# Mixed self-attention, cross-attention and product-key expert retrieval for eight sequences

A Trainium2 kernel in raw Bass, and a series of changes to it. Each change is traced through the code, then its result is given.

The kernel runs self-attention with six scaled dot-product, six cosine and four hyperbolic heads, then cross-attention over a context of 750 positions, and then a normalised product-key expert layer. In the attention part each engine has its own instruction stream, and those of TensorE, VectorE, ScalarE and GpSimd each have a loop of eight passes, one per sequence. TensorE forms projections, transposes and scores in PSUM, VectorE and ScalarE copy them out and do the softmax work, and GpSimd does rotary sums, powers and part of the hyperbolic arithmetic in SBUF. Semaphores order the engines: `Steps.at(b, n)` gives the count due at step `n` of pass `b`. On VectorE explicit `drain` calls separate a write from a later read by the same engine.

## The inputs

The reference program's inputs, by name, type and shape:

~~~text
x: float32 [8, 224, 512]
ctx_1024: float32 [8, 750, 512]
mask_1x1xSxS2_fk0: float32 [1, 1, 224, 750]
L0_attn_qkv_w: float32 [1536, 512]
L0_attn_proj_w: float32 [512, 512]
L0_attn_proj_b: float32 [512]
L0_attn_curvature: float32 [1, 4, 1, 1]
L0_xattn_Wq: float32 [512, 512]
L0_xattn_bq: float32 [512]
L0_xattn_Wk: float32 [512, 512]
L0_xattn_bk: float32 [512]
L0_xattn_Wv: float32 [512, 512]
L0_xattn_bv: float32 [512]
L0_xattn_Wo: float32 [512, 512]
L0_xattn_bo: float32 [512]
L0_ffn_w_q: float32 [512, 2048]
L0_ffn_bn_gamma: float32 [2048]
L0_ffn_bn_beta: float32 [2048]
L0_ffn_keys: float32 [8, 128, 2, 128]
L0_ffn_down_embed: float32 [16384, 512]
L0_ffn_up_embed: float32 [16384, 512]
~~~

## The kernel

This version passes the check below. Parts that the changes do not touch are left out, as marked.

~~~python
from contextlib import ExitStack
import concourse.bass as bass
from concourse import mybir
F32 = mybir.dt.float32
U32 = mybir.dt.uint32
ALU = mybir.AluOpType
ACT = mybir.ActivationFunctionType
AX_X = mybir.AxisListType.X
B, S, D = 8, 224, 512
SC = 750
H, HD = 16, 32
N_SDPA, N_HYP, N_COS = 6, 4, 6
N_DOT = N_SDPA + N_COS
HEADS = (*range(N_SDPA), *range(N_SDPA + N_HYP, H), *range(N_SDPA, N_SDPA + N_HYP))
P = 128
KC = D // P
TT = 112
NT = S // TT
CT, NC = 125, SC // 125
HC = SC // 2
HB = 3 * TT
NU = NT * H
HYW = TT + S
LN_EPS = 1e-5
NEG = -3.0e38
SQRT_HD = float(HD) ** 0.5
def spread(ap, axis, n):
    ap = ap.unsqueeze(axis)
    shape = list(ap.shape)
    shape[axis] = n
    return ap.to_broadcast(shape)
class Steps:
    def __init__(self, sem, per):
        self.sem, self.per = sem, per
    def at(self, b, n):
        return b * self.per + n
def self_units():
    return ([(t, h) for t in range(NT) for h in range(N_DOT)]
            + [(t, h) for t in range(NT) for h in range(N_DOT, H)])
UNITS = self_units()
N_SDOT = NT * N_DOT
V_SELF, V_FROM = 4, 4
ROOT_AT, LN_AT = 8, 13
RECIP_AT = 16
def build_attention(nc, a, x2_dram):
    with ExitStack() as ctx:
        def sb(name, shape, dt=F32):
            return ctx.enter_context(nc.sbuf_tensor(name, shape, dt))
        def psum(name, shape):
            return ctx.enter_context(nc.psum_tensor(name, shape, F32))
        def sem(name):
            return ctx.enter_context(nc.semaphore(name))
        def steps(name, per):
            return Steps(sem(name), per)
        w_qkv = sb("w_qkv", [P, KC, 3 * D])
        w_proj = sb("w_proj", [P, KC, D])
        w_q = sb("w_q", [P, KC, D])
        w_k = sb("w_k", [P, KC, D])
        w_v = sb("w_v", [P, KC, D])
        w_o = sb("w_o", [P, KC, D])
        proj_b = sb("proj_b", [P, D])
        bv = sb("bv", [P, D])
        bo = sb("bo", [P, D])
        bq = sb("bq", [P, KC])
        bk = sb("bk", [P, KC])
        rot_cos = sb("rot_cos", [TT, NT, HD])
        rot_sin = sb("rot_sin", [TT, NT, HD])
        curv = sb("curv", [P, N_HYP])
        mask = sb("mask", [TT, NT, SC])
        mask_bias = sb("mask_bias", [TT, NT, SC])
        ident = sb("ident", [P, P])
        causal = sb("causal", [TT, HYW])
        minus_half = sb("minus_half", [TT, NT])
        neg_curv = sb("neg_curv", [P, N_HYP])
        inv_curv = sb("inv_curv", [P, N_HYP])
        root_inv_curv = sb("root_inv_curv", [P, N_HYP])
        norm_add = sb("norm_add", [TT, N_COS + N_HYP])
        factor = sb("factor", [TT, 2 * NT, H])
        x_in = sb("x_in", [TT, NT, D])
        ctx_t = sb("ctx_t", [P, KC, SC])
        k_t = sb("k_t", [P, KC, SC])
        v_c = sb("v_c", [CT, NC, D])
        x_b = sb("x_b", [TT, NT, D])
        x_n = sb("x_n", [TT, NT, D])
        act_t = sb("act_t", [P, KC, S])
        stats = sb("stats", [TT, NT, 6])
        mean_var = sb("mean_var", [TT, NT, 2])
        var_eps = sb("var_eps", [TT, NT])
        rstd = sb("rstd", [TT, NT])
        qk = sb("qk", [TT, 2 * NT, D + P])
        sums = sb("sums", [TT, 2 * NT, N_COS + N_HYP])
        norms = sb("norms", [TT, 2 * NT, N_COS + N_HYP])
        v_s = sb("v_s", [TT, NT, D])
        keys_t = sb("keys_t", [P, KC + 1, S])
# ... lines 95 to 115 left out
        def hyp_part(blocks, t, hh):
            return blocks[:, t:2 * t + 1, hh * TT:(hh + 1) * TT]
        def by_tile(ap):
            return ap.rearrange("p (k n) -> p k n", n=TT)
# ... lines 120 to 137 left out
        qkv_done = steps("qkv_done", 3 * NT)
        rot_parts = steps("rot_parts", 2 * NT)
        rot_ready = steps("rot_ready", 2 * NT)
        vs_ready = steps("vs_ready", NT)
        sq_ready = steps("sq_ready", 2 * NT)
        sq_used = steps("sq_used", 2 * NT)
        sums_ready = steps("sums_ready", 1)
        norms_ready = steps("norms_ready", 1)
        qk_scaled = steps("qk_scaled", 2 * NT)
        qk_tr = steps("qk_tr", 3 * NT)
# ... lines 148 to 156 left out
        hyp_scaled = steps("hyp_scaled", 1)
        s_done = steps("s_done", N_SDOT)
        s_shifted = steps("s_shifted", NU)
        p_ready = steps("p_ready", NU)
# ... lines 161 to 182 left out
        def out_t(t, h):
            return ps_o[t][HD * (h % 4):HD * (h % 4 + 1), (h // 4) * TT:(h // 4 + 1) * TT]
# ... lines 185 to 187 left out
        def batch_of(view, b):
            return view[bass.ds(b, 1)].rearrange("o p t d -> (o p) t d")
# ... lines 190 to 192 left out
            def weight(dst, src, loaded):
                sp.dma_start(dst[:], src.rearrange("(c p) n -> p c n", p=P)).then_inc(loaded, 16)
# ... lines 195 to 207 left out
        def _(pe):
            def k_group(b, g, n):
                c, part = g // 2, g % 2
                for kc in range(KC):
                    mm = nc.tensor.matmul(bank[n % 4][:, 0:HC], w_k[:, kc, c * P:(c + 1) * P],
                                          ctx_t[:, kc, part * HC:(part + 1) * HC],
                                          start=(kc == 0), stop=(kc == KC - 1))
                mm.then_inc(k_done.sem, 1)
            def act_transpose(b, t):
                for c in range(KC):
                    mm = nc.tensor.transpose(ps_t[t][:, c * TT:(c + 1) * TT], x_n[:, t, c * P:(c + 1) * P],
                                             ident[0:TT, 0:TT])
                mm.then_inc(act_tr.sem, 1)
            def spread_sums(b, k):
                pe.wait_ge(inv_ready.sem, inv_ready.at(b, k + 1))
                for t in range(NT):
                    for c in range(KC):
                        mm = nc.tensor.matmul(ps_t[t][:, c * TT:(c + 1) * TT], head_rows[:, t * KC + c, :], inv_sum[:],
                                              start=True, stop=True)
                    mm.then_inc(inv_spread_done.sem, 1)
            def project(out, w, t, done):
                for kc in range(KC):
                    mm = nc.tensor.matmul(out[0:TT, :], act_t[:, kc, t * TT:(t + 1) * TT], w[:, kc, :],
                                          start=(kc == 0), stop=(kc == KC - 1))
                mm.then_inc(done.sem, 1)
# ... lines 233 to 245 left out
            with pe.Fori(0, B) as b:
                pe.wait_ge(ctx_loaded.sem, ctx_loaded.at(b, 16))
                for g in range(4):
                    k_group(b, g, g)
                for t in range(NT):
                    pe.wait_ge(xn_ready.sem, xn_ready.at(b, t + 1))
                    act_transpose(b, t)
                pe.wait_ge(w_qkv_in, 16)
                for j in range(3 * NT):
                    t, part = j // 3, j % 3
                    if part == 0:
                        pe.wait_ge(act_ready.sem, act_ready.at(b, t + 1))
                    if j < 4:
                        pe.wait_ge(k_ready.sem, k_ready.at(b, j + 1))
                    else:
                        pe.wait_ge(rot_parts.sem, rot_parts.at(b, j - 3))
                    for kc in range(KC):
                        mm = nc.tensor.matmul(bank[j % 4][0:TT, :], act_t[:, kc, t * TT:(t + 1) * TT],
                                              w_qkv[:, kc, part * D:(part + 1) * D],
                                              start=(kc == 0), stop=(kc == KC - 1))
                    mm.then_inc(qkv_done.sem, 1)
                for g, last in zip(range(4, 7), ((vs_ready, 1), (rot_parts, 3), (rot_parts, 4))):
                    pe.wait_ge(last[0].sem, last[0].at(b, last[1]))
                    k_group(b, g, g + 2)
                for g in range(3 * NT):
                    t, r = g // 3, g % 3
                    if g == 3:
                        pe.wait_ge(vs_ready.sem, vs_ready.at(b, 2))
                        k_group(b, 7, 9)
                    pe.wait_ge(qk_scaled.sem, qk_scaled.at(b, 2 * t + min(r, 1) + 1))
                    if g >= 2:
                        t0, r0 = (g - 2) // 3, (g - 2) % 3
                        if r0 == 1:
                            pe.wait_ge(k_turned.sem, k_turned.at(b, t0 + 1))
                        else:
                            pe.wait_ge(q_turned.sem, q_turned.at(b, 2 * t0 + r0 // 2 + 1))
                    for c in range(KC if r < 2 else 2):
                        src = qk[:, 2 * t + r, c * P:(c + 1) * P] if r < 2 else qk[:, 2 * t + c, D:D + P]
                        mm = nc.tensor.transpose(ps_t[g % 2][:, c * TT:(c + 1) * TT], src, ident[0:TT, 0:TT])
                    mm.then_inc(qk_tr.sem, 1)
                pe.wait_ge(q_turned.sem, q_turned.at(b, 2 * NT))
                pe.wait_ge(k_turned.sem, k_turned.at(b, NT))
                pe.wait_ge(k_ready.sem, k_ready.at(b, 2 * KC))
                for g in range(N_HYP * NT):
                    t, hh = g // N_HYP, g % N_HYP
                    nk = (t + 1) * TT
                    if g >= N_HYP:
                        pe.wait_ge(arg_ready.sem, arg_ready.at(b, g - N_HYP + 1))
                    for c in (KC - 1, KC):
# ... lines 295 to 315 left out
                def weigh(u):
                    t, h = UNITS[u]
                    pe.wait_ge(pt_ready.sem, pt_ready.at(b, u + 1))
                    for j in range(t + 1):
                        mm = nc.tensor.matmul(out_t(t, h), v_s[:, j, h * HD:(h + 1) * HD],
                                              prob_t[0:TT, u % 2, j * TT:(j + 1) * TT], start=(j == 0), stop=(j == t))
                    mm.then_inc(pv_done.sem, 1)
                pe.wait_ge(vs_ready.sem, vs_ready.at(b, NT))
                pe.wait_ge(weights_in, 16 * 4)
                for u in range(NU + 4):
                    if u < N_SDOT:
                        scores(u)
                    if 3 <= u < NU + 3:
                        turn(u - 3)
                    if V_FROM <= u < V_FROM + KC * V_SELF:
                        v_step(b, u - V_FROM)
                    if u >= 4:
                        weigh(u - 4)
                pe.wait_ge(p_ready.sem, p_ready.at(b, NU))
                nc.tensor.transpose(ps_t[0][0:NU, 0:TT], row_sum[:], ident[0:TT, 0:TT]).then_inc(sum_tr.sem, 1)
                for m in range(KC * V_SELF, KC * min(NC, V_SELF + 1)):
                    v_step(b, m)
                spread_sums(b, 0)
                for t in range(NT):
                    pe.wait_ge(act_ready.sem, act_ready.at(b, NT + t + 1))
                    project(ps_o[t], w_proj, t, proj_done)
                for m in range(KC * (V_SELF + 1), KC * NC):
                    v_step(b, m)
                for t in range(NT):
# ... lines 345 to 353 left out
                def cross_scores(u):
                    t, h = u // H, u % H
                    if u >= 2:
                        pe.wait_ge(cs_masked.sem, cs_masked.at(b, u - 1))
                    for part in range(2):
                        mm = nc.tensor.matmul(ps_s[u % 2][0:TT, part, 0:HC], q_m[:, h, t * TT:(t + 1) * TT],
                                              k_t[:, h // 4, part * HC:(part + 1) * HC], start=True, stop=True)
                    mm.then_inc(cs_done.sem, 1)
# ... lines 362 to 380 left out
                for ready in q2_ready:
                    pe.wait_ge(ready.sem, ready.at(b, KC // 2))
                for u in range(NU + 3):
                    if u < NU:
                        cross_scores(u)
                    if 2 <= u < NU + 2:
                        cross_turn(u - 2)
                    if u >= 3:
                        cross_weigh(u - 3)
                nc.tensor.transpose(ps_t[0][0:NU, 0:TT], row_sum[:], ident[0:TT, 0:TT]).then_inc(sum_tr.sem, 1)
                spread_sums(b, 1)
                for t in range(NT):
                    pe.wait_ge(act_ready.sem, act_ready.at(b, 3 * NT + t + 1))
                    project(ps_o[t], w_o, t, proj_done)
        @block.vector
        def _(dve):
            dve.wait_ge(tables_in, 16 * 9)
            nc.vector.tensor_scalar(mask_bias[:], mask[:], -1.0, 1.0, ALU.mult, ALU.add)
            nc.vector.memset(factor[:], 1.0)
            nc.vector.memset(qk[:], 0.0)
            nc.vector.memset(minus_half[:], -0.5)
            nc.vector.memset(norm_add[:], 0.0)
            nc.vector.tensor_scalar(neg_curv[:], curv[:], -1.0, None, ALU.mult)
            nc.vector.reciprocal(inv_curv[:], curv[:])
            nc.vector.drain()
            nc.vector.tensor_scalar(mask_bias[:], mask_bias[:], -1.0e10, None, ALU.mult)
            nc.vector.tensor_copy(norm_add[:, N_COS:], inv_curv[0:TT, :])
            nc.vector.memset(factor[:, 0:2 * NT:2, 0:N_SDPA], 1.0 / SQRT_HD)
            nc.vector.drain().then_inc(consts, 1)
            def norm(b, src, k):
                for t in range(NT):
                    nc.vector.bn_stats(stats[:, t, :], src[:, t, :])
                nc.vector.drain()
                for t in range(NT):
                    nc.vector.bn_aggr(mean_var[:, t, :], stats[:, t, :])
                nc.vector.drain()
                nc.vector.tensor_scalar(var_eps[:], mean_var[:, :, 1], LN_EPS, None, ALU.add)\
                    .then_inc(var_ready.sem, 1)
                dve.wait_ge(rstd_ready.sem, rstd_ready.at(b, k + 1))
                for t in range(NT):
                    nc.vector.tensor_scalar(x_n[:, t, :], src[:, t, :], mean_var[:, t, 0:1], rstd[:, t:t + 1],
                                            ALU.subtract, ALU.mult).then_inc(xn_ready.sem, 1)
            def act_out(b, k, t):
                dve.wait_ge(act_tr.sem, act_tr.at(b, NT * k + t + 1))
                nc.vector.tensor_copy(act_t[:, :, t * TT:(t + 1) * TT],
                                      ps_t[t][:, 0:KC * TT].rearrange("p (c n) -> p c n", c=KC))\
                    .then_inc(act_ready.sem, 1)
            def v_out(b, j):
                dve.wait_ge(v_done.sem, v_done.at(b, j + 1))
                nc.vector.tensor_tensor(v_c[:, j, :], bank[2 + j % 2][0:CT, :], bv[0:CT, :], ALU.add)\
                    .then_inc(v_ready.sem, 1)
            def inverses(b, k):
                dve.wait_ge(sum_tr.sem, sum_tr.at(b, k + 1))
                nc.vector.reciprocal(inv_sum[:], ps_t[0][0:NU, 0:TT]).then_inc(inv_ready.sem, 1)
# ... lines 435 to 444 left out
            with dve.Fori(0, B) as b:
# ... lines 446 to 449 left out
                for r in range(2 * NT):
# ... lines 451 to 460 left out
                    for s in range(2):
                        last = nc.vector.tensor_tensor(parts[:, :, s, :], src[:, :, 1 - s, :],
                                                       spread(rot_sin[:, t, s * HD // 2:(s + 1) * HD // 2], 1, H),
                                                       ALU.mult)
                    last.then_inc(rot_parts.sem, 1)
                for r in range(2 * NT):
                    dve.wait_ge(sq_ready.sem, sq_ready.at(b, r + 1))
                    nc.vector.tensor_reduce(sums[:, r, :], squares[:, r % 2, :].rearrange("p (h d) -> p h d", d=HD),
                                            AX_X, ALU.add).then_inc(sq_used.sem, 1)
                nc.vector.drain()
                nc.vector.tensor_tensor(sums[:], sums[:], spread(norm_add[:], 1, 2 * NT), ALU.add)\
                    .then_inc(sums_ready.sem, 1)
                dve.wait_ge(norms_ready.sem, norms_ready.at(b, 1))
                nc.vector.tensor_scalar(sums[:, :, 0:N_COS], norms[:, :, 0:N_COS], 1e-12, None, ALU.max)
                times = qk[:, :, D:].rearrange("p r (h d) -> p r h d", d=HD)
                nc.vector.tensor_copy(times[:, 0:2 * NT:2, :, 0], norms[:, 0:2 * NT:2, N_COS:])
                nc.vector.tensor_scalar(times[:, 1:2 * NT:2, :, 0], norms[:, 1:2 * NT:2, N_COS:], -1.0, None, ALU.mult)
                nc.vector.drain()
                nc.vector.reciprocal(factor[:, :, N_SDPA:N_DOT], sums[:, :, 0:N_COS])
                nc.vector.drain()
                nc.vector.tensor_scalar(factor[:, 0:2 * NT:2, N_SDPA:N_DOT], factor[:, 0:2 * NT:2, N_SDPA:N_DOT],
# ... lines 482 to 499 left out
                def shift(u):
                    t, h = UNITS[u]
                    nk, off = (t + 1) * TT, t * TT
                    if u < N_SDOT:
                        dve.wait_ge(s_done.sem, s_done.at(b, u + 1))
                        src = by_tile(bank[u % 2][0:TT, 0:nk])
                    else:
                        src = hyp_part(hyp, t, h - N_DOT)
                    if u >= 3:
                        dve.wait_ge(p_ready.sem, p_ready.at(b, u - 2))
                    dve.sem_inc(passed_dve, 1)
                    nc.vector.tensor_tensor_reduce(by_tile(neg_s[:, u % 3, 0:nk]), src,
                                                   by_tile(causal[:, off:off + nk]), -1.0, 3.4e38,
                                                   ALU.add, ALU.min, neg_max[:, u:u + 1]).then_inc(s_shifted.sem, 1)
                def turned(u):
                    t, h = UNITS[u]
                    nk = (t + 1) * TT
                    dve.wait_ge(p_tr.sem, p_tr.at(b, u + 1))
                    if u >= 2:
                        dve.wait_ge(pv_done.sem, pv_done.at(b, u - 1))
                    nc.vector.tensor_copy(prob_t[0:TT, u % 2, 0:nk], ps_t[u % 2][0:TT, 0:nk])\
                        .then_inc(pt_ready.sem, 1)
                for u in range(NU + 3):
                    if u == 7:
                        dve.wait_ge(arg1_ready.sem, arg1_ready.at(b, 1))
                        nc.vector.scalar_tensor_tensor(hyp, arg, -1.0, hyp, ALU.add, ALU.mult)\
                            .then_inc(hyp_sq_ready.sem, 1)
                    if RECIP_AT <= u < RECIP_AT + 6:
                        i = u - RECIP_AT
                        if i == 0:
                            dve.wait_ge(hyp_scaled.sem, hyp_scaled.at(b, 1))
                        part = hyp[:, i // 2, (i % 2) * 2 * TT:(i % 2 + 1) * 2 * TT]
                        nc.vector.reciprocal(part, part)
                        if i % 2 == 1:
                            nc.vector.drain()
                    if u >= V_FROM + KC + 1 and (u - V_FROM - 1) % KC == 0 and (u - V_FROM - 1) // KC <= V_SELF:
                        v_out(b, (u - V_FROM - 1) // KC - 1)
                    if u < NU:
                        shift(u)
                    if u >= 3:
                        turned(u - 3)
                dve.wait_ge(pv_done.sem, pv_done.at(b, NU))
                inverses(b, 0)
                if V_SELF < NC:
                    v_out(b, V_SELF)
                outputs(b, 0)
                dve.wait_ge(xb_ready.sem, xb_ready.at(b, 1))
                dve.wait_ge(x2_stored.sem, x2_stored.at(b, 16))
                for t in range(NT):
# ... lines 549 to 552 left out
                norm(b, x1, 1)
                for j in range(V_SELF + 1, NC):
                    v_out(b, j)
                for t in range(NT):
                    act_out(b, 1, t)
                for c in range(1, KC, 2):
                    dve.wait_ge(q2_done.sem, q2_done.at(b, c + 1))
                    for i in range(4):
                        rows = slice(HD * i, HD * (i + 1))
                        last = nc.vector.tensor_scalar(q_m[rows, 4 * c + i, :], bank[c][rows, 0:S], bq[rows, c:c + 1],
                                                       None, ALU.add)
                    last.then_inc(q2_ready[1].sem, 1)
                def masked(u):
                    t = u // H
# ... lines 567 to 573 left out
                def shifted(u):
                    t = u // H
                    dve.wait_ge(cs_masked.sem, cs_masked.at(b, u + 1))
                    dve.sem_inc(passed_dve, 1)
                    nc.vector.tensor_tensor_reduce(neg_s[:, u % 3, :], neg_s[:, u % 3, :], mask_bias[:, t, :], -1.0, 3.4e38,
                                                   ALU.add, ALU.min, neg_max[:, u:u + 1]).then_inc(cs_shifted.sem, 1)
# ... lines 580 to 590 left out
        def _(act):
# ... lines 592 to 594 left out
                             (bk, a["bk"]), (bq, a["bq"]),
                             (proj_b, a["proj_b"].partition_broadcast(P)), (bv, a["bv"].partition_broadcast(P)),
                             (bo, a["bo"].partition_broadcast(P))):
                act.dma_start(dst[:], src).then_inc(tables_in, 16)
            act.sem_inc(x2_stored.sem, 16)
            act.wait_ge(consts, 1)
            nc.scalar.activation(root_inv_curv[:], inv_curv[:], ACT.Sqrt)
            def k_out(b, g, n):
                act.wait_ge(k_done.sem, k_done.at(b, g + 1))
                c, part = g // 2, g % 2
                nc.scalar.activation(k_t[:, c, part * HC:(part + 1) * HC], bank[n % 4][:, 0:HC], ACT.Identity,
                                     bias=bk[:, c:c + 1]).then_inc(k_ready.sem, 1)
            nc.scalar.drain().then_inc(consts, 1)
            with act.Fori(0, B) as b:
                for g in range(4):
                    k_out(b, g, g)
                for t in range(NT):
                    j = 3 * t + 2
                    act.wait_ge(qkv_done.sem, qkv_done.at(b, j + 1))
                    nc.scalar.copy(v_s[:, t, :], bank[j % 4][0:TT, :]).then_inc(vs_ready.sem, 1)
                k_out(b, 4, 6)
                act.wait_ge(sums_ready.sem, sums_ready.at(b, 1))
                nc.scalar.activation(norms[:], sums[:], ACT.Sqrt).then_inc(norms_ready.sem, 1)
                for g in range(5, 7):
                    k_out(b, g, g + 2)
                for g in range(3 * NT):
                    t, r = g // 3, g % 3
                    if r == 1:
                        continue
                    if g == 3:
                        k_out(b, 7, 9)
                    act.wait_ge(qk_tr.sem, qk_tr.at(b, g + 1))
                    cols = slice(t * TT, (t + 1) * TT)
                    for i in range(4):
                        rows = slice(HD * i, HD * (i + 1))
                        dst = q_m[rows, i:H:4, cols] if r == 0 else q_m[rows, H + i:H + i + 1, cols]
                        n = KC if r == 0 else 1
                        last = nc.scalar.copy(dst, ps_t[g % 2][rows, 0:n * TT].rearrange("p (c n) -> p c n", n=TT))
                    if r == 2:
                        last = nc.scalar.copy(keys_t[:, KC, cols], ps_t[g % 2][:, TT:2 * TT])
                    last.then_inc(q_turned.sem, 1)
                for u in range(NU):
                    t, h = UNITS[u]
                    nk = (t + 1) * TT
                    if u == ROOT_AT:
                        act.wait_ge(hyp_sq_ready.sem, hyp_sq_ready.at(b, 1))
                        nc.scalar.activation(hyp, hyp, ACT.Sqrt).then_inc(hyp_root_ready.sem, 1)
                    if u == LN_AT:
                        act.wait_ge(hyp_sum_ready.sem, hyp_sum_ready.at(b, 1))
                        nc.scalar.activation(hyp, hyp, ACT.Ln).then_inc(hyp_ln_ready.sem, 1)
                    act.wait_ge(s_shifted.sem, s_shifted.at(b, u + 1))
# ... lines 646 to 650 left out
                for c in range(0, KC, 2):
                    act.wait_ge(q2_done.sem, q2_done.at(b, c + 1))
                    for i in range(4):
                        rows = slice(HD * i, HD * (i + 1))
                        last = nc.scalar.activation(q_m[rows, 4 * c + i, :], bank[c][rows, 0:S], ACT.Identity,
                                                    bias=bq[rows, c:c + 1])
                    last.then_inc(q2_ready[0].sem, 1)
                def cross_exp(u):
                    act.wait_ge(cs_shifted.sem, cs_shifted.at(b, u + 1))
                    if u >= 3:
                        act.wait_ge(cp_tr.sem, cp_tr.at(b, 2 * u - 4))
                    nc.scalar.activation(prob[:, u % 3, :], neg_s[:, u % 3, :], ACT.Exp, bias=neg_max[:, u:u + 1],
                                         scale=-1.0, accum_out=row_sum[:, u:u + 1]).then_inc(cp_ready.sem, 1)
                def cross_turned(u):
                    for i in range(2):
                        act.wait_ge(cp_tr.sem, cp_tr.at(b, 2 * u + i + 1))
                        if u >= 2 and i == 0:
                            act.wait_ge(cpv_done.sem, cpv_done.at(b, u - 1))
                        nc.scalar.copy(prob_t[0:CT, u % 2, i * HB:(i + 1) * HB], ps_t[i][0:CT, 0:HB])\
                            .then_inc(cpt_ready.sem, 1)
# ... lines 671 to 677 left out
            act.wait_ge(x2_stored.sem, 16 * (B + 1))
        @block.gpsimd
        def _(pool):
            nc.gpsimd.memset(ident[:], 0.0)
            nc.gpsimd.memset(head_rows[:], 0.0)
            nc.gpsimd.memset(q_m[:], 0.0)
            nc.gpsimd.memset(causal[:], 0.0).then_inc(pool_consts, 1)
            pool.wait_ge(pool_consts, 1)
            nc.gpsimd.affine_select(out=ident[:], in_=ident[:], compare_op=ALU.not_equal, fill=1.0, base=0,
                                    pattern=[[-1, P]], channel_multiplier=1).then_inc(pool_consts, 1)
            nc.gpsimd.affine_select(out=head_rows[:].rearrange("r k (g d) -> r k g d", d=HD),
                                    in_=head_rows[:].rearrange("r k (g d) -> r k g d", d=HD),
                                    compare_op=ALU.not_equal, fill=1.0, base=0,
                                    pattern=[[-4, NT * KC], [-1, 4], [0, HD]], channel_multiplier=1)
            nc.gpsimd.affine_select(out=causal[:, 0:TT], in_=causal[:, 0:TT], compare_op=ALU.is_ge, fill=NEG, base=0,
                                    pattern=[[-1, TT]], channel_multiplier=1)
            nc.gpsimd.affine_select(out=causal[:, TT:], in_=causal[:, TT:], compare_op=ALU.is_ge, fill=NEG, base=TT,
                                    pattern=[[-1, S]], channel_multiplier=1).then_inc(pool_consts, 1)
            pool.wait_ge(consts, 2)
            with pool.Fori(0, B) as b:
                def root(k):
                    pool.wait_ge(var_ready.sem, var_ready.at(b, k + 1))
                    nc.gpsimd.tensor_tensor(rstd[:], var_eps[:], minus_half[:], ALU.pow).then_inc(rstd_ready.sem, 1)
                root(0)
                nc.gpsimd.tensor_tensor(x_b[:], x_in[:], spread(proj_b[0:TT, :], 1, NT), ALU.add)\
                    .then_inc(xb_ready.sem, 1)
                for r in range(2 * NT):
                    pool.wait_ge(rot_parts.sem, rot_parts.at(b, r + 1))
                    nc.gpsimd.tensor_tensor(qk[:, r, 0:D], rot_a[:, r % 2, :], rot_b[:, r % 2, :], ALU.add)\
                        .then_inc(rot_ready.sem, 1)
                    pool.wait_ge(rot_ready.sem, rot_ready.at(b, r + 1))
                    if r >= 2:
                        pool.wait_ge(sq_used.sem, sq_used.at(b, r - 1))
                    heads = qk[:, r, N_SDPA * HD:D]
                    nc.gpsimd.tensor_tensor(squares[:, r % 2, :], heads, heads, ALU.mult).then_inc(sq_ready.sem, 1)
                pool.wait_ge(arg_ready.sem, arg_ready.at(b, N_HYP * NT))
                pool.sem_inc(passed_pool, 1)
                nc.gpsimd.tensor_scalar(hyp, arg, 1.0, None, ALU.add).then_inc(arg1_ready.sem, 1)
                pool.wait_ge(hyp_root_ready.sem, hyp_root_ready.at(b, 1))
                nc.gpsimd.tensor_tensor(hyp, hyp, arg, ALU.add).then_inc(hyp_sum_ready.sem, 1)
                pool.wait_ge(hyp_ln_ready.sem, hyp_ln_ready.at(b, 1))
                pool.sem_inc(passed_pool, 1)
                for hh in range(N_HYP):
                    part = hyp[:, :, hh * TT:(hh + 1) * TT]
                    last = nc.gpsimd.tensor_scalar(part, part, root_inv_curv[0:TT, hh:hh + 1], 1e-6, ALU.mult, ALU.add)
                last.then_inc(hyp_scaled.sem, 1)
                root(1)
                nc.gpsimd.tensor_tensor(x_b[:], x1[:], spread(bo[0:TT, :], 1, NT), ALU.add)\
                    .then_inc(x1b_ready.sem, 1)
HF = 8
KD = 128
NK = 128
TOP = 8
NF = 2 * HF
TOK = B * S
NTF = TOK // P
QC = 4
QN = TOK // QC
TPB = 4
NG = -(-NTF // TPB)
RING = 6
HU = TOP // 2
BN_EPS = 1e-5
PICK = NTF * TOP
GELU_C = (2.0 / 3.141592653589793) ** 0.5
def build_norm(nc, x2_dram, acc, xn_all, xn_t, ident):
    with ExitStack() as ctx:
        def sb(name, shape, dt=F32):
            return ctx.enter_context(nc.sbuf_tensor("n_" + name, shape, dt))
        def sem(name):
            return ctx.enter_context(nc.semaphore("n_" + name))
# ... lines 749 to 754 left out
        ps_t = [ctx.enter_context(nc.psum_tensor(f"n_ps_t{i}", [P, 512], F32)) for i in range(2)]
# ... lines 756 to 766 left out
        def _(sp):
            for i in range(2):
                n = slice(0, 2) if i == 0 else slice(2, NTF)
                if i == 1:
                    sp.wait_ge(x_loaded, 16)
                sp.dma_start(acc[:, n, :], x2_v[:, n, :]).then_inc(x_loaded, 16)
        @block.gpsimd
        def _(pool):
            nc.gpsimd.memset(minus_half[:], -0.5).then_inc(half_ready, 1)
            pool.sem_inc(copied, 2)
            pool.wait_ge(half_ready, 1)
            with pool.Fori(0, NTF // 2) as i:
                for s in range(2):
                    pool.wait_ge(var_ready, 2 * i + s + 1)
                    nc.gpsimd.tensor_tensor(rstd[:], var_eps[:], minus_half[:], ALU.pow).then_inc(rstd_ready, 1)
                    pool.wait_ge(normed, 2 * i + s + 1)
                    nc.gpsimd.tensor_copy(xn_all[:, bass.ds(2 * i + s, 1), :].rearrange("p o d -> p (o d)"),
                                          xn[:, s, :]).then_inc(copied, 1)
        @block.tensor
# ... lines 786 to 815 left out
        def _(act):
            act.sem_inc(turned_out, 2)
            with act.Fori(0, NTF // 2) as i:
                for s in range(2):
                    act.wait_ge(turned, 2 * i + s + 1 + 2)
                    nc.scalar.copy(xn_t[:, :, bass.ds((2 * i + s) * P, P)],
                                   ps_t[s][:].rearrange("p (c n) -> p c n", c=KC)).then_inc(turned_out, 1)
def build_experts(nc, a, out, acc, xn_all, xn_t, ident):
    with ExitStack() as ctx:
        def sb(name, shape, dt=F32):
            return ctx.enter_context(nc.sbuf_tensor("e_" + name, shape, dt))
        def psum(name, shape):
            return ctx.enter_context(nc.psum_tensor("e_" + name, shape, F32))
        def sem(name):
            return ctx.enter_context(nc.semaphore("e_" + name))
# ... lines 831 to 893 left out
        def nth(head, half):
            return 2 * head + half
        def uses(slot):
            return (2 * NTF - 1 - slot) // RING + 1
        def first(head):
            return isinstance(head, int) and head == 0
        def group(g):
            return range(g * TPB, min(NTF, (g + 1) * TPB))
        PE_STEPS = {0: [("project", 0, 0)], 1: [("project", 0, 1)], 3: [("match", 0, 0)],
                    4: [("match", 0, 1), ("project", 1, 0)], 5: [("project", 1, 1)], 7: [("match", 1, 0)],
                    8: [("match", 1, 1)]}
        ACT_STEPS = {2: [("affine", 0, 0)], 3: [("match", 0, 0)], 4: [("match", 0, 1)], 6: [("affine", 1, 0)],
                     7: [("match", 1, 0)], 8: [("match", 1, 1)], 10: [("soften", 0, 0)]}
        DVE_STEPS = {2: [("affine", 0, 0)], 4: [("search", 0, 0)], 5: [("search", 0, 1)], 6: [("affine", 1, 0)],
                     8: [("search", 1, 0)], 9: [("search", 1, 1)], 10: [("pairs", 0, 0)], 11: [("choice", 0, 0)]}
        N_STEPS = 12
# ... lines 910 to 923 left out
        def _(sp):
# ... lines 925 to 928 left out
            def block_in(head, half):
                f = head + half * HF
                src = w_v[bass.ds(f, 1)].rearrange("o p c n -> (o p) c n")
                sp.dma_start(w_q[:, half], src).then_inc(w_loaded[half], 16)
                src = k_v[bass.ds(f, 1)].rearrange("o p n -> (o p) n")
                sp.dma_start(keys[:, half], src).then_inc(w_loaded[half], 16)
# ... lines 935 to 944 left out
            sp.wait_ge(out_stored, 16 * NTF)
        @block.gpsimd
        def _(pool):
            nc.gpsimd.iota(eight[:], [[1, TOP]], channel_multiplier=0, allow_small_or_imprecise_dtypes=True)\
                .then_inc(iota_ready, 1)
            table = a["experts"]
            with pool.Fori(0, HF) as h:
                pool.wait_ge(idx_ready, h + 1)
                pool.sem_inc(passed_pool, 1)
                for v in range(2 * NTF):
                    if v % NTF == 0:
                        part = slice(v // NTF * PICK // 2, (v // NTF + 1) * PICK // 2)
                        nc.gpsimd.tensor_copy(idx[:, part], idx_next[:, part]).then_inc(idx_here, 1)
                        pool.wait_ge(idx_here, 2 * h + v // NTF + 1)
                    last = v - RING if v >= RING else v + (2 * NTF - 1 - v) // RING * RING - 2 * NTF
                    pool.wait_ge(rows_used, 2 * NTF * h + last + 1 + RING)
                    pool.sem_inc(passed_pool, 1)
                    for k in range(HU):
                        e = v * HU + k
                        pool.indirect_dma_start(rows[:, v % RING, k, :], None, table[:, :],
                                                bass.IndirectOffsetOnAxis(ap=idx[:, e:e + 1], axis=0))\
                            .then_inc(rows_in[v % RING], 16)
# ... lines 967 to 990 left out
            def steps(head, k):
                for stage, half, part in PE_STEPS.get(k, ()):
                    (project if stage == "project" else match_keys)(head, half, part)
# ... lines 994 to 1002 left out
            def unit(h, t, step):
                step()
                if t >= 1:
                    weigh_rows(h, t - 1)
# ... lines 1007 to 1009 left out
        def _(dve):
# ... lines 1011 to 1029 left out
            def search(head, half, part):
# ... lines 1031 to 1037 left out
                for i in tiles:
                    last = nc.vector.max_index(best_at[:, half, i, :], best[:, half, i, :], q_t[:, i * NK:(i + 1) * NK])
                if part == 1:
                    last.then_inc(searched, 1)
            def pairs(head):
                nc.vector.drain()
# ... lines 1044 to 1089 left out
            def weights(h, t):
                s = t % 2
                dve.wait_ge(tanh_ready, NTF * h + t + 1)
                nc.vector.scalar_tensor_tensor(tanh[:, s, :], tanh[:, s, :], 1.0, hidden[:, s, :], ALU.add, ALU.mult)
                nc.vector.drain()
                nc.vector.scalar_tensor_tensor(weight[:, s, :], tanh[:, s, :], 0.5, gate[:, t * TOP:(t + 1) * TOP],
                                               ALU.mult, ALU.mult).then_inc(weight_ready, 1)
            def add_rows(h, t):
                dve.wait_ge(rows_used, 2 * (NTF * h + t) + 2 + RING)
                nc.vector.tensor_tensor(acc[:, t, :], acc[:, t, :], ps_out[t % 2][:], ALU.add).then_inc(acc_done, 1)
            def start(h):
                nc.vector.drain()
                nc.vector.tensor_copy(gate[:], gate_next[:])
                nc.vector.drain()
# ... lines 1104 to 1123 left out
            def finish(h):
                weights(h, NTF - 1)
                for t in (NTF - 2, NTF - 1):
                    add_rows(h, t)
# ... lines 1128 to 1132 left out
        def _(act):
            def affine(head, half):
                n = nth(head, half)
                act.wait_ge(bn_var, n + 1)
                nc.scalar.activation(std[:], var_eps[:], ACT.Sqrt).then_inc(bn_std, 1)
                act.wait_ge(affine_ready, n + 1)
                if not (first(head) and half == 0):
# ... lines 1140 to 1143 left out
            def match_out(head, half, part):
                n = nth(head, half)
                for g in (2 * part, 2 * part + 1):
                    act.wait_ge(sims_made, NG * n + g + 1)
                    tiles = group(g)
                    nc.scalar.copy(q_t[:, tiles[0] * NK:(tiles[-1] + 1) * NK], ps_m[g % 2][:, 0:len(tiles) * NK])\
                        .then_inc(sims_ready, 1)
            def soften(head):
                act.wait_ge(soft_in, head + 1)
                nc.scalar.activation(soft[:], soft[:], ACT.Exp).then_inc(soft_out, 1)
            def steps(head, k):
                for stage, half, part in ACT_STEPS.get(k, ()):
                    if stage == "affine":
                        affine(head, half)
                    elif stage == "match":
                        match_out(head, half, part)
                    else:
                        soften(head)
            def diagonals(h, t):
                act.wait_ge(weight_ready, NTF * h + t + 1)
                for k in range(TOP):
                    if k % HU == 0:
                        act.wait_ge(rows_used, 2 * (NTF * h + t) + k // HU - 1 + RING)
                    nc.scalar.activation(diag[:, k, :], ident[:], ACT.Copy, scale=weight[:, t % 2, k:k + 1])\
                        .then_inc(diag_ready, 1)
            def unit(h, t, step):
                if t >= 1:
                    diagonals(h, t - 1)
                act.wait_ge(cubic_ready, NTF * h + t + 1)
                nc.scalar.activation(tanh[:, t % 2, :], cubic[:, t % 2, :], ACT.Tanh, scale=GELU_C)\
                    .then_inc(tanh_ready, 1)
                step()
            run_heads(act, steps, lambda h: None, unit, lambda h: diagonals(h, NTF - 1))
def build(nc, a, out):
    x2_dram = nc.dram_tensor("x2_dram", [TOK, D], F32, kind="Internal").ap()
    build_attention(nc, a, x2_dram)
    with ExitStack() as ctx:
        def sb(name, shape):
            return ctx.enter_context(nc.sbuf_tensor(name, shape, F32))
# ... lines 1183 to 1186 left out
        with ExitStack() as setup:
            ready = setup.enter_context(nc.semaphore("ident_ready"))
            block = setup.enter_context(nc.Block())
            @block.gpsimd
            def _(pool):
                nc.gpsimd.memset(ident[:], 0.0).then_inc(ready, 1)
                pool.wait_ge(ready, 1)
                nc.gpsimd.affine_select(out=ident[:], in_=ident[:], compare_op=ALU.not_equal, fill=1.0, base=0,
                                        pattern=[[-1, P]], channel_multiplier=1)
        build_norm(nc, x2_dram, acc, xn_all, xn_t, ident)
        build_experts(nc, a, out, acc, xn_all, xn_t, ident)
def kernel(**inputs):
# ... lines 1199 to 1229 left out
    aps = {k: nc.dram_tensor("in_" + k, v.shape, mb.dt.from_np(v.dtype), kind="ExternalInput").ap() for k, v in arrays.items()}
    out = nc.dram_tensor("out_0", (B, S, D), mb.dt.float32, kind="ExternalOutput").ap()
# ... lines 1232 to 1234 left out
~~~

## The check

Each version is built for the chip and then run in the instruction-level simulator with its race detector on. The run must end, and the outputs must be finite and agree with the reference within bounds. A version can fail by a data race (a PSUM bank conflict among them), a semaphore race, a deadlock, NaN or inf, wrong values, a read of memory that it has not written, or a refusal by the build. The simulator fills memory that was never written with NaN and refuses most reads of bytes that still belong to an earlier tile.

## Change 1, to the kernel above

~~~diff
--- before.py
+++ after.py
@@ -621,8 +621,6 @@
                     t, r = g // 3, g % 3
                     if r == 1:
                         continue
-                    if g == 3:
-                        k_out(b, 7, 9)
                     act.wait_ge(qk_tr.sem, qk_tr.at(b, g + 1))
                     cols = slice(t * TT, (t + 1) * TT)
                     for i in range(4):
~~~

The change removes ScalarE's `k_out(b, 7, 9)` call from the `g == 3` step of its loop over `3 * NT`, and leaves TensorE's `k_group(b, 7, 9)` as it was. Two things are to be checked: whether every part of `k_t` is written before `cross_scores` reads it, and whether `k_ready` reaches each count that TensorE waits for, `k_ready.at(b, 2 * KC)` included.

`k_out` is the only printed writer of `k_t`: group `g` fills block `g // 2`, half `g % 2`. ScalarE now calls it for groups 0 to 3, for 4, and for 5 and 6. Group 7 is block 3, columns 375 to 749. TensorE's product for it stays in `bank[1]`, and `cross_scores` for heads 12 to 15 would read `k_t` bytes that were never written.

`k_ready` gains one per `k_out`, so the first pass brings it to 7. After its transposes TensorE meets `pe.wait_ge(k_ready.sem, k_ready.at(b, 2 * KC))`, which asks for 8. ScalarE has moved on to `for u in range(NU):` and waits for `s_shifted.at(b, 1)`. VectorE adds that in `shift(0)`, which itself waits for `s_done.at(b, 1)`, and TensorE calls `scores(0)` only behind the wait on `k_ready`.

The next `k_out` lies in ScalarE's second pass, behind that same loop. The circle closes with `k_ready` at 7. The unwritten half of block 3 is never read, because `cross_scores` stands later in TensorE's stream.

Verdict: it deadlocks.

Result: the version deadlocked.

~~~text
DeadlockException: Deadlock detected!
simulate(): machine quiescent with 43 timeline(s) still parked — deadlock:
  core 0 I-1572: parked on SemWait { wait: SyncWait { sync_type: semaphore, id: 130, ant_name: Some("hyp_done"), wait_mode: sem_ge_reg, wait_value: None, wait_reg: Some("DVE_tmp_1569") }, receive_overhead_ns: 7 }
  core 0 I-1574: parked on DeviceAcquire { device: Engine { engine: DVE, component: WAIT_STAGE }, role: OTHER, parts: DeviceParts { mask: 65535, mode: 0 } }
  core 0 I-2299: parked on DeviceAcquire { device: Engine { engine: Activation, component: WAIT_STAGE }, role: OTHER, parts: DeviceParts { mask: 65535, mode: 0 } }
[cut]
~~~

## Change 2, to the kernel above

This one passes the check and is taken as given; a later change starts from it.

~~~diff
--- before.py
+++ after.py
@@ -39,9 +39,8 @@
             + [(t, h) for t in range(NT) for h in range(N_DOT, H)])
 UNITS = self_units()
 N_SDOT = NT * N_DOT
-V_SELF, V_FROM = 4, 4
+V_SELF, V_FROM = 6, 4
 ROOT_AT, LN_AT = 8, 13
-RECIP_AT = 16
 def build_attention(nc, a, x2_dram):
     with ExitStack() as ctx:
         def sb(name, shape, dt=F32):
@@ -70,6 +69,7 @@
         mask_bias = sb("mask_bias", [TT, NT, SC])
         ident = sb("ident", [P, P])
         causal = sb("causal", [TT, HYW])
+        half = sb("half", [TT, 40])
         minus_half = sb("minus_half", [TT, NT])
         neg_curv = sb("neg_curv", [P, N_HYP])
         inv_curv = sb("inv_curv", [P, N_HYP])
@@ -264,14 +264,11 @@
                                               w_qkv[:, kc, part * D:(part + 1) * D],
                                               start=(kc == 0), stop=(kc == KC - 1))
                     mm.then_inc(qkv_done.sem, 1)
-                for g, last in zip(range(4, 7), ((vs_ready, 1), (rot_parts, 3), (rot_parts, 4))):
+                for g, last in zip(range(4, 8), ((vs_ready, 1), (rot_parts, 3), (rot_parts, 4), (vs_ready, 2))):
                     pe.wait_ge(last[0].sem, last[0].at(b, last[1]))
                     k_group(b, g, g + 2)
                 for g in range(3 * NT):
                     t, r = g // 3, g % 3
-                    if g == 3:
-                        pe.wait_ge(vs_ready.sem, vs_ready.at(b, 2))
-                        k_group(b, 7, 9)
                     pe.wait_ge(qk_scaled.sem, qk_scaled.at(b, 2 * t + min(r, 1) + 1))
                     if g >= 2:
                         t0, r0 = (g - 2) // 3, (g - 2) % 3
@@ -398,6 +395,7 @@
             nc.vector.tensor_scalar(mask_bias[:], mask[:], -1.0, 1.0, ALU.mult, ALU.add)
             nc.vector.memset(factor[:], 1.0)
             nc.vector.memset(qk[:], 0.0)
+            nc.vector.memset(half[:], 0.5)
             nc.vector.memset(minus_half[:], -0.5)
             nc.vector.memset(norm_add[:], 0.0)
             nc.vector.tensor_scalar(neg_curv[:], curv[:], -1.0, None, ALU.mult)
@@ -524,8 +522,8 @@
                         dve.wait_ge(arg1_ready.sem, arg1_ready.at(b, 1))
                         nc.vector.scalar_tensor_tensor(hyp, arg, -1.0, hyp, ALU.add, ALU.mult)\
                             .then_inc(hyp_sq_ready.sem, 1)
-                    if RECIP_AT <= u < RECIP_AT + 6:
-                        i = u - RECIP_AT
+                    if N_SDOT - 2 <= u < N_SDOT + 4:
+                        i = u - (N_SDOT - 2)
                         if i == 0:
                             dve.wait_ge(hyp_scaled.sem, hyp_scaled.at(b, 1))
                         part = hyp[:, i // 2, (i % 2) * 2 * TT:(i % 2 + 1) * 2 * TT]
@@ -612,17 +610,12 @@
                     j = 3 * t + 2
                     act.wait_ge(qkv_done.sem, qkv_done.at(b, j + 1))
                     nc.scalar.copy(v_s[:, t, :], bank[j % 4][0:TT, :]).then_inc(vs_ready.sem, 1)
-                k_out(b, 4, 6)
-                act.wait_ge(sums_ready.sem, sums_ready.at(b, 1))
-                nc.scalar.activation(norms[:], sums[:], ACT.Sqrt).then_inc(norms_ready.sem, 1)
-                for g in range(5, 7):
+                for g in range(4, 8):
                     k_out(b, g, g + 2)
                 for g in range(3 * NT):
                     t, r = g // 3, g % 3
                     if r == 1:
                         continue
-                    if g == 3:
-                        k_out(b, 7, 9)
                     act.wait_ge(qk_tr.sem, qk_tr.at(b, g + 1))
                     cols = slice(t * TT, (t + 1) * TT)
                     for i in range(4):
@@ -710,6 +703,9 @@
                         pool.wait_ge(sq_used.sem, sq_used.at(b, r - 1))
                     heads = qk[:, r, N_SDPA * HD:D]
                     nc.gpsimd.tensor_tensor(squares[:, r % 2, :], heads, heads, ALU.mult).then_inc(sq_ready.sem, 1)
+                pool.wait_ge(sums_ready.sem, sums_ready.at(b, 1))
+                nc.gpsimd.tensor_tensor(norms[:].rearrange("p r h -> p (r h)"), sums[:].rearrange("p r h -> p (r h)"),
+                                        half[:], ALU.pow).then_inc(norms_ready.sem, 1)
                 pool.wait_ge(arg_ready.sem, arg_ready.at(b, N_HYP * NT))
                 pool.sem_inc(passed_pool, 1)
                 nc.gpsimd.tensor_scalar(hyp, arg, 1.0, None, ALU.add).then_inc(arg1_ready.sem, 1)
~~~

## Change 3, to the kernel above

~~~diff
--- before.py
+++ after.py
@@ -524,8 +524,8 @@
                         dve.wait_ge(arg1_ready.sem, arg1_ready.at(b, 1))
                         nc.vector.scalar_tensor_tensor(hyp, arg, -1.0, hyp, ALU.add, ALU.mult)\
                             .then_inc(hyp_sq_ready.sem, 1)
-                    if RECIP_AT <= u < RECIP_AT + 6:
-                        i = u - RECIP_AT
+                    if N_SDOT - 2 <= u < N_SDOT + 4:
+                        i = u - (N_SDOT - 2)
                         if i == 0:
                             dve.wait_ge(hyp_scaled.sem, hyp_scaled.at(b, 1))
                         part = hyp[:, i // 2, (i % 2) * 2 * TT:(i % 2 + 1) * 2 * TT]
~~~

The change starts the six `hyp` reciprocal steps in VectorE's self-attention loop at `u = N_SDOT - 2` in place of `RECIP_AT`, with the steps themselves unaltered. Two things are to be checked: whether every part of `hyp` that a `shift` reads has been inverted and drained by then, and whether the later wait on `hyp_scaled` can be met without any engine waiting in a circle.

`i = u - (N_SDOT - 2)` takes 0 to 5 at `u` = 22 to 27. Steps 0 and 1 invert the two halves of block 0, steps 2 and 3 block 1, steps 4 and 5 block 2, and `nc.vector.drain()` follows each odd `i`. `UNITS` gives hyperbolic units `t` = 0 at `u` = 24 to 27, reading block 0, and `t` = 1 at 28 to 31, reading blocks 1 and 2. The drains at 23, 25 and 27 therefore precede every `shift` of the block concerned, and the reciprocals at 24 to 27 touch blocks that those shifts do not read.

`hyp_scaled` comes from GpSimd after `hyp_ln_ready`, which ScalarE gives at `u` = 13 after `hyp_sum_ready`. GpSimd gives that after `hyp_root_ready`, from ScalarE at `u` = 8 after `hyp_sq_ready`, which VectorE gives at `u` = 7. To reach step 13 ScalarE has waited for `s_shifted` up to 13. VectorE has issued `shift` for units 0 to 21 before it waits at 22, so nothing in the chain depends on a VectorE instruction behind that wait.

Verdict: it passes the check.

Result: the version passed the check.

## Change 4, on top of change 2

~~~diff
--- before.py
+++ after.py
@@ -264,7 +264,7 @@
                                               w_qkv[:, kc, part * D:(part + 1) * D],
                                               start=(kc == 0), stop=(kc == KC - 1))
                     mm.then_inc(qkv_done.sem, 1)
-                for g, last in zip(range(4, 8), ((vs_ready, 1), (rot_parts, 3), (rot_parts, 4), (vs_ready, 2))):
+                for g, last in zip(range(4, 7), ((vs_ready, 1), (rot_parts, 3), (rot_parts, 4))):
                     pe.wait_ge(last[0].sem, last[0].at(b, last[1]))
                     k_group(b, g, g + 2)
                 for g in range(3 * NT):
~~~

The change shortens TensorE's `zip` of late key groups from four entries to three, so this loop issues groups 4 to 6, while ScalarE's loop over `range(4, 8)` stays. Two things are to be checked: whether `bank[1]` holds the key product that `k_out(b, 7, 9)` copies into `k_t`, and whether `k_done` reaches every count that `k_out` waits for.

`k_out(b, 7, 9)` copies from `bank[n % 4]`, which is `bank[1]`. The shortened `zip` issues `k_group` for 4, 5 and 6 into banks 2, 3 and 0, and the version it starts from has no other call for group 7. The last product in `bank[1]` is therefore `j` = 5, the value projection of tile 1, and not a key product. ScalarE does not copy it into `k_t`, because `k_out` first waits for `k_done`.

`k_done` gains one per `k_group`: four early groups and three late ones make 7 on the first pass. `k_out(b, 7, 9)` waits for `k_done.at(b, 8)`, so ScalarE stops there, before its loop over `3 * NT`. TensorE issues the transposes for `g` = 0 and 1. At `g` = 2 it computes `t0` = 0 and `r0` = 0 and waits for `q_turned.at(b, 1)`. Only ScalarE increments `q_turned`, in the loop behind its own wait. TensorE's next `k_group` is in its second pass, so `k_done` stays at 7, `q_turned` stays at 0, and each engine waits for the other.

Verdict: it deadlocks.

Result: the version deadlocked.

~~~text
DeadlockException: Deadlock detected!
simulate(): machine quiescent with 11 timeline(s) still parked — deadlock:
  Core 0: PE waits for ACT, ACT waits for PE.
  The program has branches, so an instruction said to be still to come may never run.
  Core 0: PE is stuck at I-214 (Matmult, kernel.py:281): q_turned (Sem128) is 0 and must be >= 1. ACT I-2270 (TensorCopy, kernel.py:625) would add 1, but comes 5 instructions after I-2263, where ACT is stuck; 3 more instructions would add to it.
  Core 0: ACT is stuck at I-2263 (Activation, kernel.py:603): k_done (Sem116) is 7 and must be >= 8. PE I-107 (Matmult, kernel.py:212) adds 1 on each pass of its loop, and PE is stuck in that loop at I-214; 6 more instructions would add to it.
[cut]
~~~
